# A change to a kernel

A Trainium2 kernel in raw Bass. Each change is traced through the code before it is run; then its result is given, and at the end why.

## The inputs

The reference program's inputs, by name, type and shape:

~~~text
x: float32 [8, 128, 512]
ctx_4096: float32 [8, 128, 512]
L0_attn_w_in: float32 [1284, 512]
L0_attn_conv_w: float32 [768, 4]
L0_attn_conv_b: float32 [768]
L0_attn_A_log: float32 [4]
L0_attn_D: float32 [4]
L0_attn_dt_bias: float32 [4]
L0_attn_w_out: float32 [512, 512]
L0_attn_ln1_w: float32 [512]
L0_attn_ln2_w: float32 [512]
L0_attn_gate_w: float32 [1792, 512]
L0_attn_up_w: float32 [1792, 512]
L0_attn_down_w: float32 [512, 1792]
L0_ffn_W_up: float32 [512, 512]
L0_ffn_gate_w: float32 [4, 512]
L0_ffn_expert_bias: float32 [4]
L0_ffn_lora_A: float32 [4, 8, 512]
L0_ffn_lora_B: float32 [4, 512, 8]
~~~

## The kernel

This version passes the check below. Parts that the changes do not touch are left out, as marked.

~~~python
from contextlib import ExitStack
import concourse.bass as bass
from concourse import mybir
F32 = mybir.dt.float32
F32R = mybir.dt.float32r
BF16 = mybir.dt.bfloat16
ALU = mybir.AluOpType
ACT = mybir.ActivationFunctionType
AX = mybir.AxisListType
LN_EXP = "natural_log_exp_and_others"
P = 128
D = 512
DC = D // P
B = 8
L = 128
TOK = B * L
HALF = TOK // 2
HB = B // 2
H = 4
INTER = 1792
NM = INTER // P
E = 4
RANK = 8
EPS = 1e-5
FUTURE = 1e30
CH = 1024
N_IN = 11
N_CONV = 6
IN_CHUNKS = (N_IN + 1) // 2
OUT_CHUNK = IN_CHUNKS
GU_CHUNK = OUT_CHUNK + 2
LOOP_CHUNK = GU_CHUNK + 2
N_CHUNKS = LOOP_CHUNK + 3 * (NM // 2)
RAW = 3
SEGS = ((0, 8), (8, 10), (10, 12), (12, 14))
END_SEGS = ((0, 7), (7, 8), (8, 9), (9, 10), (10, 14))
IN_ORDER = ((0, 0), (1, 0), (0, 1), (1, 1)) + tuple((m, hf) for m in range(2, N_IN) for hf in range(2))
N_CONST = 11
def raw_slot(n):
    return (n - LOOP_CHUNK) % RAW
def build(nc, x, ctx, ctxT, wstream, conv_w, conv_b, a_log, d_skip, dt_bias, ln1_w, ln2_w,
          gate_lora, expert_bias, lora_b, out):
    es = ExitStack()
    with es:
        def sb(name, shape, dt=F32):
            return es.enter_context(nc.sbuf_tensor(name, shape, dt))
        def sem(name):
            return es.enter_context(nc.semaphore(name))
# ... lines 49 to 52 left out
        x2S = cols[:, :, :, NM * P:NM * P + 2 * P]
# ... lines 54 to 71 left out
        future = spare[:, D:2 * D].rearrange("p (h q) -> p h q", h=H)
        ln1r = big[:, 13312:13824]
        ln2r = big[:, 13824:14336]
        hid = big[:, :].rearrange("p (t n) -> p t n", t=B)
        hn = tmp[:, 0:1024].rearrange("p (b n) -> p b n", b=2)
        acc = tmp[:, 1024:2048].rearrange("p (b n) -> p b n", b=2)
        dt_row = tmp[0:H, 2048:3072]
        sel = tmp[0:H, 3072:3584].rearrange("p (h q) -> p h q", h=H)
        u1 = tmp[:, 0:512]
        u2 = tmp[:, 512:1536].rearrange("p (b n) -> p b n", b=2)
        u3 = tmp[:, 1536:2048]
        qT = tmp[:, 2048:2560]
        x2T = tmp[:, 2560:3072]
        ex = tmp[:, 3072:3200]
        exT = tmp[:, 3200:3328]
        zm = tmp[:, 3328:3456]
        stats = tmp[:, 3456:3474].rearrange("p (k s) -> p k s", k=3)
        lg = tmp[:, 3488:3488 + 3 * E].rearrange("p (k e) -> p k e", k=3)
        idle = dec[:, 0, 0:2, :].bitcast(BF16)
        xb = sb("xb", [P, 2, P + 2 * H])
        ident = sb("ident", [P, P])
        identb = sb("identb", [P, P], BF16)
        ones = sb("ones", [H, P])
        small = sb("small", [P, 23])
        epsc = small[:, 0:1]
# ... lines 97 to 103 left out
        ga = sb("ga", [P, DC, E + E * RANK])
        zmT = sb("zmT", [3 * E * RANK, P], F32R)
        lbS = sb("lbS", [3 * E * RANK, D], F32R)
        eb = sb("eb", [P, E])
        codes = sb("codes", [P, E])
        ssq = sb("ssq", [P, 2, B])
        rst = sb("rst", [P, 2, B])
        mv = small[:, 17:23].rearrange("p (k s) -> p k s", k=3)
        lrs = small[:, 9:12]
        sm = small[:, 12:15]
        gm = small[:, 15:17]
        bank = [es.enter_context(nc.psum_tensor(f"bank{i}", [P, D], F32)) for i in range(8)]
        x_in = [sem(f"x_in{t}") for t in range(B)]
        const_in = sem("const_in")
        ln1_in = sem("ln1_in")
        raw_in = [sem(f"raw_in{i}") for i in range(RAW)]
        ctx_in = [sem(f"ctx_in{i}") for i in range(2)]
        stored = sem("stored")
        stored_u1 = sem("stored_u1")
        pool_setup = sem("pool_setup")
        zm_clear = sem("zm_clear")
        vec_setup = sem("vec_setup")
        idle_ok = sem("idle_ok")
        expa_ok = sem("expa_ok")
        w_hi = sem("w_hi")
        w_lo = sem("w_lo")
        ring_lo = sem("ring_lo")
        sq1, lr1, rs1, hn1 = sem("sq1"), sem("lr1"), sem("rs1"), sem("hn1")
        hT_ps, hT_hi, hT_lo = sem("hT_ps"), sem("hT_hi"), sem("hT_lo")
        ip_done, ip_used, z_done = sem("ip_done"), sem("ip_used"), sem("z_done")
        sp_step, sp_exp, sp_ln = sem("sp_step"), sem("sp_exp"), sem("sp_ln")
# ... lines 135 to 145 left out
        ln_u, ln_st, ln_mv, ln_log, ln_rs, ln_out = (
            [sem(f"ln{i}_{what}") for i in (1, 2, 3)] for what in ("u", "st", "mv", "log", "rs", "out"))
# ... lines 148 to 150 left out
        route_ps, lg_step, z_step, zm_ok = sem("route_ps"), sem("lg_step"), sem("z_step"), sem("zm_ok")
        zmT_ps, zmT_ok, ffn_ps = sem("zmT_ps"), sem("zmT_ok"), sem("ffn_ps")
        block = es.enter_context(nc.Block())
        def tok(b):
            return bass.ts(b, L)
        def token_cols(t, part):
            return colsT[:, t // HB, part, :, bass.ts(t % HB, P)]
        def half(hf):
            return bass.ts(hf, HALF)
        def blocks(ap):
            return ap.rearrange("p (c q) -> p c q", c=DC)
        def context(t):
            return (big[:, bass.ds(t * (NM * P), D)], big[:, bass.ds(t * (NM * P) + D, D)])
        @block.sync
        def _(sp):
            def load_chunk(n):
                sp.dma_start(raw[:, raw_slot(n), :], wstream[n]).then_inc(raw_in[raw_slot(n)], 16)
            for t in range(2):
                sp.dma_start(rows[:, t, :], x[t]).then_inc(x_in[t], 16)
            sp.dma_start(ln1r, ln1_w.partition_broadcast(P)).then_inc(ln1_in, 16)
            for t in range(2, HB):
                sp.dma_start(rows[:, t, :], x[t]).then_inc(x_in[t], 16)
            load_chunk(0)
            for dst, src in ((alog[:, :], a_log), (dtb[:, :], dt_bias), (cw[:, :, :], conv_w),
                             (cb[:, :], conv_b), (dsk[:, :], d_skip.partition_broadcast(P)),
                             (ln2r, ln2_w.partition_broadcast(P)), (ga[:, :, :], gate_lora),
                             *((lb[bass.ts(i, E * RANK), :], lora_b) for i in range(3)), (eb[:, :], expert_bias.partition_broadcast(P))):
                sp.dma_start(dst, src).then_inc(const_in, 16)
            for t in range(HB, B):
                sp.dma_start(rows[:, t, :], x[t]).then_inc(x_in[t], 16)
            load_chunk(1)
            load_chunk(2)
            for n in range(RAW, LOOP_CHUNK):
                sp.wait_ge(w_lo, n - RAW + 1)
                load_chunk(n)
            for i in range(RAW):
                sp.wait_ge(w_lo, LOOP_CHUNK + i - RAW + 1)
                load_chunk(LOOP_CHUNK + i)
            with sp.Fori(1, NM // 2) as j:
                chunks = [sp.snap(3 * j + (LOOP_CHUNK + i)) for i in range(RAW)]
                for i in range(RAW):
                    if i == 0:
                        sp.wait_ge(w_lo, j + LOOP_CHUNK)
                    else:
                        sp.wait_ge(ring_lo, 2 * j + (i - 2))
                    sp.dma_start(raw[:, i, :], wstream[bass.ds(chunks[i], 1)]
                                 .rearrange("a p n -> (a p) n")).then_inc(raw_in[i], 16)
            for t in range(B):
                sp.wait_ge(hid_lo, t + 1)
                if t >= 2:
                    sp.wait_ge(ctx_in[t % 2], 32 * (t // 2))
                keyT, key = context(t)
                sp.dma_start(keyT, ctxT[t]).then_inc(ctx_in[t % 2], 16)
                sp.dma_start(key, ctx[t]).then_inc(ctx_in[t % 2], 16)
            sp.wait_ge(stored, 16 * (B - 1))
            sp.wait_ge(stored_u1, 16)
        @block.gpsimd
        def _(pool):
            pool.memset(ident[:, :], 0.0).then_inc(pool_setup, 1)
            pool.memset(sel, 1.0).then_inc(pool_setup, 1)
            pool.wait_ge(pool_setup, 2)
            pool.affine_select(out=ident[:, :], in_=ident[:, :], compare_op=ALU.not_equal, fill=1.0,
                               base=0, pattern=[[-1, P]], channel_multiplier=1).then_inc(pool_setup, 1)
            pool.affine_select(out=sel, in_=sel, compare_op=ALU.is_equal, fill=0.0,
                               base=0, pattern=[[-1, H], [0, P]], channel_multiplier=1).then_inc(pool_setup, 1)
            pool.memset(future, 0.0).then_inc(pool_setup, 1)
            pool.wait_ge(pool_setup, 5)
            pool.tensor_copy(identb[:, :], ident[:, :]).then_inc(pool_setup, 1)
            pool.affine_select(out=future, in_=future, compare_op=ALU.is_ge, fill=FUTURE, base=0,
                               pattern=[[0, H], [1, L]], channel_multiplier=-1).then_inc(pool_setup, 1)
            for e in range(E):
                mm = pool.memset(codes[:, e:e + 1], float(E - e))
            mm.then_inc(pool_setup, 1)
            def lo_part(n, dst, hi):
                pool.wait_ge(w_hi, n + 1)
                pool.tensor_tensor(dst, raw[:, raw_slot(n), :], hi.bitcast(F32), ALU.subtract).then_inc(w_lo, 1)
            for n in range(IN_CHUNKS):
                lo_part(n, ringS[:, n % 2, 1, :], ringS[:, n % 2, 0, :])
                if n == 0:
                    pool.wait_ge(const_in, 16 * N_CONST)
                    pool.tensor_copy(lbS[:, :], lb[:, :]).then_inc(lb_ok, 1)
                    pool.wait_ge(lb_ok, 1)
                    third = slice(2 * E * RANK, 3 * E * RANK)
                    pool.tensor_tensor(lbS[third, :], lb[third, :], lbS[third, :].bitcast(F32), ALU.subtract) \
                        .then_inc(lb_ok, 1)
                    pool.wait_ge(lb_ok, 2)
            def skip(b):
                d = dec[:, b % 2, :, :]
                if b == 0:
                    pool.wait_ge(vec_setup, 2)
                pool.wait_ge(att_ok, H * (b + 1))
                pool.tensor_tensor(d, d, dI, ALU.add).then_inc(attd_ok, 1)
            def residual(b):
                pool.wait_ge(h_ok, b + 1)
                pool.tensor_tensor(rows[:, b, :], rows[:, b, :], acc[:, b % 2, :], ALU.add).then_inc(hx_ok, 1)
            skip(0)
            skip(1)
            for i in range(2):
                lo_part(OUT_CHUNK + i, wdS[:, 1, bass.ts(i, CH)], wdS[:, 0, bass.ts(i, CH)])
            for b in range(B + 1):
                if b + 2 < B:
                    skip(b + 2)
                if b >= 1:
                    residual(b - 1)
                if b == 4:
                    for i in range(2):
                        lo_part(GU_CHUNK + i, ringS[:, i, 1, :], ringS[:, i, 0, :])
            pool.memset(zm, 0.0).then_inc(zm_clear, 1)
            with pool.Fori(0, NM // 2) as j:
                pool.wait_ge(w_hi, 3 * j + (LOOP_CHUNK + 1))
                pool.tensor_tensor(wdS_t[:, bass.ds(j * CH + NM * D, CH)], raw[:, 0, :],
                                   wdS_t[:, bass.ds(j * CH, CH)].bitcast(F32), ALU.subtract).then_inc(w_lo, 1)
        N_DVE_IP = 2 + 2 * N_CONV
        IN_BANK = [2 + n % 6 if n <= N_DVE_IP else (7, 2, 3, 4)[(n - N_DVE_IP - 1) % 4] for n in range(2 * N_IN)]
        def conv_product(i):
            return IN_ORDER.index((1 + i // 2, i % 2))
        def three_pass(pe, ps, a_hi, a_lo, b_hi, b_lo, first, last):
            pe.matmul(ps, a_hi, b_lo, start=first, stop=False)
            pe.matmul(ps, a_hi, b_hi, start=False, stop=False)
            return pe.matmul(ps, a_lo, b_hi, start=False, stop=last)
        @block.tensor
        def _(pe):
            def turn_h(t):
                pe.wait_ge(hn1, t + 1)
                if t >= 2:
                    pe.wait_ge(hT_lo, t - 1)
                for c in range(DC):
                    mm = pe.transpose(bank[t % 2][:, bass.ts(c, P)], hn[:, t % 2, bass.ts(c, P)], ident[:, :])
                mm.then_inc(hT_ps, 1)
            def in_proj(n, parts=1, part=0):
                m, hf = IN_ORDER[n]
# ... lines 282 to 297 left out
                if part == parts - 1:
                    mm.then_inc(ip_done, 1)
            def scores_of(b):
                pe.wait_ge(cs_ok, b + 1)
# ... lines 302 to 317 left out
            def y_of(b):
                pe.wait_ge(attd_ok, b + 1)
                pe.wait_ge(xb_ok, b + 1)
                if b >= 1:
                    pe.wait_ge(y_gated, b)
                else:
                    pe.wait_ge(z_done, 6)
                pe.matmul(bank[7][:, :], xb[:, b % 2, 0:P], dec[:, b % 2, :, :], start=True, stop=True) \
                    .then_inc(y_ps, 1)
# ... lines 327 to 337 left out
            def turn_h2(b, bk):
                pe.wait_ge(hn2, b + 1)
                if b >= 1:
                    pe.wait_ge(h2_lo, b if bk == 4 else B - 2)
                for c in range(DC):
                    mm = pe.transpose(bank[bk][:, bass.ts(c, P)], acc[:, b % 2, bass.ts(c, P)], ident[:, :])
                mm.then_inc(h2_ps, 1)
            def gate_up(par, hf):
                for g in range(2):
                    for c in range(DC):
                        col = g * D + c * P
                        mm = three_pass(pe, bank[4 * par + 2 * hf + g][:, :],
                                        ringS[:, par, 0, col:col + P], ringS[:, par, 1, col:col + P],
                                        colsT[:, hf, 0, c, :], colsT[:, hf, 1, c, :], c == 0, c == DC - 1)
                mm.then_inc(gu_done, 1)
            def keep_warm(count):
                for _ in range(count):
                    pe.matmul(bank[7][:, :], idle[:, 0, 0:P], idle, start=True, stop=True)
            WARM = (4, 4, 2, 2, 2)
# ... lines 357 to 405 left out
            with pe.Fori(1, NM // 2) as j:
                for hf in range(2):
                    for par in range(2):
# ... lines 409 to 411 left out
                        gate_up(par, hf)
            def down(t, par, seg, first_use, segs=SEGS):
                k0, k1 = segs[seg]
                if k0 == 0:
                    pe.wait_ge(hid_lo, t + 1)
                    if not first_use:
                        pe.wait_ge(ln_u[0], t - 1)
                for k in range(k0, k1):
                    mm = three_pass(pe, bank[par][:, :], hidS[:, par, 0, bass.ts(k, P)],
                                    hidS[:, par, 1, bass.ts(k, P)], wdS[:, 0, bass.ts(k, D)],
                                    wdS[:, 1, bass.ts(k, D)], k == 0, k == NM - 1)
                if k1 == NM:
                    mm.then_inc(down_ps, 1)
            def turn_x1(t):
                pe.wait_ge(ln_out[0], t + 1)
                for c in range(DC):
                    mm = pe.transpose(bank[2][:, bass.ts(c, P)], u1[:, bass.ts(c, P)], ident[:, :])
                mm.then_inc(q_ps, 1)
            def attend(t, par):
                pe.wait_ge(q_ok, t + 1)
                pe.wait_ge(ctx_in[par], 16 * (t + 2 - par))
                keyT, _ = context(t)
                for c in range(DC):
                    mm = pe.matmul(bank[4][:, 0:P], qT[:, bass.ts(c, P)], blocks(keyT)[:, c, :],
                                   start=(c == 0), stop=(c == DC - 1))
                mm.then_inc(sc_ps, 1)
            def turn_ex(t):
                pe.wait_ge(ex_ok, t + 1)
                pe.transpose(bank[4][:, P:2 * P], ex, ident[:, :]).then_inc(exT_ps, 1)
            def mix(t):
                pe.wait_ge(exT_ok, t + 1)
                _, key = context(t)
                pe.matmul(bank[5][:, :], exT, key, start=True, stop=True).then_inc(pv_ps, 1)
            def turn_x2(t, par):
                pe.wait_ge(ln_out[1], t + 1)
                for c in range(DC):
                    mm = pe.transpose(bank[3][:, bass.ts(c, P)], u2[:, par, bass.ts(c, P)], ident[:, :])
                mm.then_inc(x2_ps, 1)
            def route(t):
                pe.wait_ge(x2_ok, t + 1)
                for c in range(DC):
                    mm = pe.matmul(bank[7][:, 0:E + E * RANK], x2T[:, bass.ts(c, P)], ga[:, c, :],
                                   start=(c == 0), stop=(c == DC - 1))
                mm.then_inc(route_ps, 1)
            def base(t, first_use=False):
                pe.wait_ge(x2_lo, t + 1)
                if first_use:
                    pe.wait_ge(ring_lo, NM)
                else:
                    pe.wait_ge(ln_u[2], t)
                for c in range(DC):
                    b_, q = c // 2, bass.ts(c % 2, P)
                    three_pass(pe, bank[6][:, :], x2S[:, b_, 0, q], x2S[:, b_, 1, q],
                               ringS[:, c // 2, 0, bass.ts(c % 2, D)], ringS[:, c // 2, 1, bass.ts(c % 2, D)],
                               c == 0, False)
            def turn_z(t):
                pe.wait_ge(zm_ok, t + 1)
                pe.transpose(bank[7][:, P:2 * P], zm, ident[:, :]).then_inc(zmT_ps, 1)
            def lora(t):
                pe.wait_ge(zmT_ok, t + 1)
                pe.matmul(bank[6][:, :], zmT[:, :], lbS[:, :], start=False, stop=True).then_inc(ffn_ps, 1)
            def tail(t, par, d=True, a=True, f=True, first_d=False, first_f=False):
                if d:
                    down(t, par, 0, first_d)
                if a:
                    turn_x1(t - 1)
                if f:
                    turn_x2(t - 2, par)
                if d:
                    down(t, par, 1, first_d)
                if a:
                    attend(t - 1, 1 - par)
                if f:
                    route(t - 2)
                    base(t - 2, first_f)
                if a:
                    turn_ex(t - 1)
                if d:
                    down(t, par, 2, first_d)
                if f:
                    turn_z(t - 2)
                if a:
                    mix(t - 1)
                if d:
                    down(t, par, 3, first_d)
                if f:
                    lora(t - 2)
# ... lines 499 to 516 left out
            down(last, 1, 4, False, END_SEGS)
            route(last - 2)
            base(last - 2)
            turn_x2(last - 1, 0)
            turn_x1(last)
            turn_z(last - 2)
            attend(last, 1)
            lora(last - 2)
            turn_ex(last)
            route(last - 1)
            mix(last)
            base(last - 1)
            turn_z(last - 1)
            lora(last - 1)
            turn_x2(last, 1)
            route(last)
            base(last)
            turn_z(last)
            lora(last)
        @block.scalar
        def _(act):
            def hi_part(n, dst):
                landed = sum(raw_slot(i) == raw_slot(n) for i in range(n + 1))
                act.wait_ge(raw_in[raw_slot(n)], 16 * landed)
                act.activation(dst, raw[:, raw_slot(n), :], ACT.Copy).then_inc(w_hi, 1)
            def ring_hi(n):
                if n >= 2:
                    act.wait_ge(ip_done, 4 * (n - 1))
                hi_part(n, ringS[:, n % 2, 0, :])
            def squares(i, t, src, squared):
                act.activation(sq_out, src, ACT.Square, accum_out=ssq[:, i, t:t + 1]).then_inc(squared, 1)
            def rms(i, t0, t1, squared, logged, done):
                r = rst[:, i, t0:t1]
                act.wait_ge(squared, t1)
                act.activation(r, ssq[:, i, t0:t1], ACT.Ln, bias=epsc[:, :], scale=1.0 / D).then_inc(logged, t1 - t0)
                act.wait_ge(logged, t1)
                act.activation(r, r, ACT.Exp, scale=-0.5).then_inc(done, t1 - t0)
            def norm1(t0, t1):
                for t in range(t0, t1):
                    act.wait_ge(x_in[t], 16)
                    if t:
                        act.wait_ge(sq1, t)
                    squares(0, t, rows[:, t, :], sq1)
                if t0 == 0:
                    act.wait_ge(vec_setup, 1)
                rms(0, t0, t1, sq1, lr1, rs1)
            def hi_of_hT(t):
                act.wait_ge(hT_ps, t + 1)
                act.activation(token_cols(t, 0), blocks(bank[t % 2][:, :]), ACT.Copy).then_inc(hT_hi, 1)
            def softplus(hf):
                v = negcs[:, half(hf)]
                act.wait_ge(sp_step, 3 * (hf + 1))
                act.activation(v, v, ACT.Exp).then_inc(sp_exp, 1)
                act.wait_ge(sp_exp, hf + 1)
                act.activation(v, v, ACT.Ln, bias=onec[0:H, :]).then_inc(sp_ln, 1)
            def conv_last_tap(i):
                m, n = i // 2, conv_product(i)
                act.wait_ge(ip_done, n + 1)
                if i >= 2:
                    act.wait_ge(cv_done, i - 1)
                act.activation(acc[:, i % 2, :], bank[IN_BANK[n]][:, :], ACT.Identity,
                               bias=cb[:, m:m + 1], scale=cw[:, m, 3:4]).then_inc(cv_init, 1)
            def conv_silu(i):
                m, hf = i // 2, i % 2
                act.wait_ge(cv_tap, 3 * (i + 1))
                dst = xT[:, half(hf)] if m == 0 else bT[:, half(hf)] if m == 1 else cT[:, m - 2, half(hf)]
                act.activation(dst, acc[:, i % 2, :], ACT.Silu).then_inc(cv_done, 1)
            def z_silu(i):
                n = N_DVE_IP + i
                act.wait_ge(ip_done, n + 1)
                if i == 0:
                    act.wait_ge(lb_ok, 2)
                act.activation(szT[:, i // 2, half(i % 2)], bank[IN_BANK[n]][:, :], ACT.Silu).then_inc(z_done, 1)
            def decay(b):
                act.wait_ge(s1_done, b + 1)
                if b >= 2:
                    act.wait_ge(y_ps, b - 1)
                act.activation(xb[:, b % 2, :], bank[5][:, 0:P + 2 * H], ACT.Copy).then_inc(xb_ok, 1)
                act.wait_ge(xb_ok, b + 1)
                for h in range(H):
                    act.activation(dec[:, b % 2, h, :], bank[b % 2][:, bass.ts(h, L)], ACT.Exp,
                                   bias=xb[:, b % 2, P + h:P + h + 1], scale=-1.0).then_inc(dec_exp, 1)
            def hi_of_y(b):
                act.wait_ge(y_gated, b + 1)
                act.activation(token_cols(b, 0), blocks(hn[:, b % 2, :]), ACT.Copy).then_inc(y_hi, 1)
            def norm2(b):
                act.wait_ge(h_ok, b + 1)
                squares(1, b, acc[:, b % 2, :], sq2)
                rms(1, b, b + 1, sq2, lr2, rs2)
            def hi_of_h2(b, bk):
                act.wait_ge(h2_ps, b + 1)
                act.activation(token_cols(b, 0), blocks(bank[bk][:, :]), ACT.Copy).then_inc(h2_hi, 1)
            act.preload_act_table_set(LN_EXP)
            norm1(0, 2)
# ... lines 611 to 622 left out
            act.wait_ge(const_in, 16 * N_CONST)
            act.activation(expa[:, :], alog[:, :], ACT.Exp).then_inc(expa_ok, 1)
            softplus(0)
            softplus(1)
# ... lines 627 to 657 left out
            hi_of_h2(B - 1, 7)
            def sg(v, par, hf, first_use):
                act.wait_ge(gu_done, v + 1)
                if not first_use:
                    act.wait_ge(hid_ok, v - 1)
                act.activation(hn[:, par, :], bank[4 * par + 2 * hf][:, :], ACT.Silu).then_inc(sg_ok, 1)
            landed = [sum(raw_slot(n) == i for n in range(LOOP_CHUNK)) for i in range(RAW)]
            def loop_hi(j, i, dst):
                act.wait_ge(raw_in[i], 16 * j + 16 * (landed[i] + 1))
                act.activation(dst, raw[:, i, :], ACT.Copy).then_inc(w_hi, 1)
            def pair(j, first_use, last=False):
                sg(4 * j, 0, 0, first_use)
                sg(4 * j + 1, 1, 0, first_use)
                loop_hi(j, 0, wdS_t[:, bass.ds(j * CH, CH)])
                if last:
                    act.wait_ge(hid_ok, 2 * NM - 2)
                    act.activation(hidS[:, 0, 0, :], big[:, 0:NM * P], ACT.Copy).then_inc(hid_hi, 1)
                sg(4 * j + 2, 0, 1, False)
                loop_hi(j, 1, ringS[:, 0, 0, :])
                sg(4 * j + 3, 1, 1, False)
            pair(0, True)
            loop_hi(0, 2, ringS[:, 1, 0, :])
            with act.Fori(1, NM // 2 - 1) as j:
                pair(j, False)
                loop_hi(j, 2, ringS[:, 1, 0, :])
            pair(NM // 2 - 1, False, last=True)
            loop_hi(NM // 2 - 1, 2, ringS[:, 1, 0, :])
            def split_hid(t, par, first_use=False):
                if not first_use:
                    act.wait_ge(down_ps, t - 1)
                act.activation(hidS[:, par, 0, :], big[:, bass.ds(t * (NM * P), NM * P)], ACT.Copy) \
                    .then_inc(hid_hi, 1)
            def rstd(i, t):
                act.wait_ge(ln_mv[i], t + 1)
                act.activation(lrs[:, i:i + 1], mv[:, i, 1:2], ACT.Ln, bias=epsc[:, :]).then_inc(ln_log[i], 1)
                act.wait_ge(ln_log[i], t + 1)
                act.activation(lrs[:, i:i + 1], lrs[:, i:i + 1], ACT.Exp, scale=-0.5).then_inc(ln_rs[i], 1)
            def store(t, u=u3, done=stored):
                act.wait_ge(ln_out[2], t + 1)
                act.dma_start(out[bass.ds(t, 1)].rearrange("a p n -> (a p) n"), u).then_inc(done, 16)
            def copy_q(t):
                act.wait_ge(q_ps, t + 1)
                act.activation(qT, bank[2][:, :], ACT.Copy).then_inc(q_ok, 1)
            def copy_x2(t):
                act.wait_ge(x2_ps, t + 1)
                act.activation(x2T, bank[3][:, :], ACT.Copy).then_inc(x2_ok, 1)
            def exp_scores(t):
                act.wait_ge(mx_ok, t + 1)
                act.activation(ex, bank[4][:, 0:P], ACT.Exp, bias=sm[:, 0:1], accum_out=sm[:, 1:2]) \
                    .then_inc(ex_ok, 1)
                act.wait_ge(exT_ps, t + 1)
                act.activation(exT, bank[4][:, P:2 * P], ACT.Copy).then_inc(exT_ok, 1)
            def copy_z(t):
                act.wait_ge(zmT_ps, t + 1)
                act.activation(zmT[:, :], bank[7][0:3 * E * RANK, P:2 * P], ACT.Copy).then_inc(zmT_ok, 1)
            def tail(t, par, a=True, f=True, g=True, split=True, first_split=False):
                if a:
                    rstd(0, t - 1)
                if g:
                    rstd(2, t - 3)
                if split:
                    split_hid(t + 1, 1 - par, first_split)
                if a:
                    copy_q(t - 1)
                if f:
                    copy_x2(t - 2)
                if g:
                    store(t - 3)
                if a:
                    exp_scores(t - 1)
                if f:
                    copy_z(t - 2)
                if a:
                    rstd(1, t - 1)
# ... lines 732 to 741 left out
            rstd(2, last - 3)
            copy_q(last - 1)
            copy_x2(last - 2)
            store(last - 3)
            exp_scores(last - 1)
            rstd(1, last - 1)
            rstd(0, last)
            copy_x2(last - 1)
            copy_q(last)
            copy_z(last - 2)
            exp_scores(last)
            rstd(1, last)
            rstd(2, last - 2)
            copy_z(last - 1)
            store(last - 2)
            copy_x2(last)
            rstd(2, last - 1)
            store(last - 1, u1, stored_u1)
            copy_z(last)
            rstd(2, last)
            store(last)
        @block.vector
        def _(v):
            v.memset(epsc[:, :], EPS)
            v.memset(idle, 0.0).then_inc(idle_ok, 1)
            v.memset(ones[:, :], 1.0)
            v.memset(onec[:, :], 1.0).then_inc(vec_setup, 1)
            def norm1(t):
                v.wait_ge(rs1, t + 1)
                if t == 0:
                    v.wait_ge(ln1_in, 16)
                if t >= 2:
                    v.wait_ge(hT_ps, t - 1)
                v.scalar_tensor_tensor(out=hn[:, t % 2, :], in0=rows[:, t, :], scalar=rst[:, 0, t:t + 1],
                                       in1=ln1r, op0=ALU.mult, op1=ALU.mult).then_inc(hn1, 1)
            def low(t, src, hi_ready, done):
                v.wait_ge(hi_ready, t + 1)
                v.tensor_tensor(token_cols(t, 1), blocks(src), token_cols(t, 0).bitcast(F32),
                                ALU.subtract).then_inc(done, 1)
            def low1(t):
                low(t, bank[t % 2][:, :], hT_hi, hT_lo)
# ... lines 783 to 788 left out
            def softplus_in(hf):
# ... lines 790 to 792 left out
                if hf == 0:
                    v.wait_ge(const_in, 16 * N_CONST)
                v.tensor_scalar(dt_row[:, half(hf)], n_ps, dtb[:, 0:1], 0.0, ALU.add, ALU.max).then_inc(sp_step, 1)
                v.tensor_scalar(dst, n_ps, dtb[:, 0:1], None, ALU.add).then_inc(sp_step, 1)
                v.wait_ge(sp_step, 3 * hf + 2)
                v.scalar_tensor_tensor(out=dst, in0=dst, scalar=-1.0, in1=dst, op0=ALU.mult, op1=ALU.min) \
                    .then_inc(sp_step, 1)
                v.sem_inc(ip_used, 1)
            def time_steps(hf):
                h_ = half(hf)
                v.wait_ge(sp_ln, hf + 1)
                v.tensor_tensor(dt_row[:, h_], dt_row[:, h_], negcs[:, h_], ALU.add).then_inc(dt_ok, 1)
                v.wait_ge(dt_ok, hf + 1)
                v.wait_ge(expa_ok, 1)
                v.tensor_scalar(negcs[:, h_], dt_row[:, h_], expa[:, 0:1], None, ALU.mult).then_inc(a_ok, 1)
                v.wait_ge(a_ok, hf + 1)
                for b in range(HB * hf, HB * (hf + 1)):
                    v.tensor_tensor_scan(negcs[:, tok(b)], ones[:, :], negcs[:, tok(b)], 0.0,
                                         ALU.mult, ALU.add).then_inc(cs_ok, 1)
            def conv_taps(i):
                m = i // 2
# ... lines 814 to 816 left out
                for s in range(1, 4):
                    if s > 1:
                        v.wait_ge(cv_tap, 3 * i + s - 1)
                    v.scalar_tensor_tensor(out=dst[:, :, s:L], in0=src[:, :, 0:L - s],
                                           scalar=cw[:, m, 3 - s:4 - s], in1=dst[:, :, s:L],
                                           op0=ALU.mult, op1=ALU.add).then_inc(cv_tap, 1)
                v.wait_ge(cv_tap, 3 * i + 3)
                v.sem_inc(ip_used, 1)
# ... lines 825 to 832 left out
            for h in range(H):
                mm = v.tensor_scalar(dI[:, h, :], ident[:, :], dsk[:, h:h + 1], None, ALU.mult)
            mm.then_inc(vec_setup, 1)
            time_steps(1)
            def att(b):
                v.wait_ge(dec_exp, H * (b + 1))
                for h in range(H):
                    v.scalar_tensor_tensor(out=dec[:, b % 2, h, :], in0=bank[6][:, bass.ts(h, L)],
                                           scalar=xb[:, b % 2, P + H + h:P + H + h + 1],
                                           in1=dec[:, b % 2, h, :], op0=ALU.mult, op1=ALU.mult).then_inc(att_ok, 1)
            def gate_y(b):
                v.wait_ge(y_ps, b + 1)
                if b == 0:
                    v.wait_ge(z_done, 2 * H)
                v.tensor_tensor(blocks(hn[:, b % 2, :]), blocks(bank[7][:, :]), szT[:, :, tok(b)], ALU.mult) \
                    .then_inc(y_gated, 1)
            def add_h(b):
                v.wait_ge(op_done, b + 1)
                if b >= 2:
                    v.wait_ge(h2_ps, b - 1)
                v.tensor_tensor(acc[:, b % 2, :], bank[2 + b % 2][:, :], rows[:, b, :], ALU.add).then_inc(h_ok, 1)
            def norm2(b):
                v.wait_ge(rs2, b + 1)
                v.wait_ge(hx_ok, b + 1)
                v.scalar_tensor_tensor(out=acc[:, b % 2, :], in0=acc[:, b % 2, :], scalar=rst[:, 1, b:b + 1],
                                       in1=ln2r, op0=ALU.mult, op1=ALU.mult).then_inc(hn2, 1)
            att(0)
            att(1)
# ... lines 861 to 875 left out
            def hidden(n, m, par, hf):
                dst = hid[:, HB * hf:HB * (hf + 1), bass.ds(m * P, P)]
                v.wait_ge(sg_ok, n + 1)
                v.tensor_tensor(dst, blocks(hn[:, par, :]), blocks(bank[4 * par + 2 * hf + 1][:, :]), ALU.mult) \
                    .then_inc(hid_ok, 1)
            def ring_low(j, par):
                v.wait_ge(w_hi, 3 * j + (LOOP_CHUNK + par + 2))
                v.tensor_tensor(ringS[:, par, 1, :], raw[:, par + 1, :], ringS[:, par, 0, :].bitcast(F32),
                                ALU.subtract).then_inc(ring_lo, 1)
            def pair(j, last=False):
                hidden(4 * j, 2 * j, 0, 0)
                hidden(4 * j + 1, 2 * j + 1, 1, 0)
                if last:
                    v.wait_ge(hid_hi, 1)
                    v.tensor_tensor(hidS[:, 0, 1, :], big[:, 0:NM * P], hidS[:, 0, 0, :].bitcast(F32),
                                    ALU.subtract).then_inc(hid_lo, 1)
                hidden(4 * j + 2, 2 * j, 0, 1)
                ring_low(j, 0)
                hidden(4 * j + 3, 2 * j + 1, 1, 1)
            with v.Fori(0, NM // 2 - 1) as j:
                pair(j)
                ring_low(j, 1)
            pair(NM // 2 - 1, last=True)
            ring_low(NM // 2 - 1, 1)
            def split_hid(t, par):
                v.wait_ge(hid_hi, t + 1)
                v.tensor_tensor(hidS[:, par, 1, :], big[:, bass.ds(t * (NM * P), NM * P)],
                                hidS[:, par, 0, :].bitcast(F32), ALU.subtract).then_inc(hid_lo, 1)
            def moments(i, t, u):
                v.wait_ge(ln_u[i], t + 1)
                v.bn_stats(stats[:, i, :], u).then_inc(ln_st[i], 1)
                v.wait_ge(ln_st[i], t + 1)
                v.bn_aggr(mv[:, i, :], stats[:, i, :]).then_inc(ln_mv[i], 1)
            def normed(i, t, u):
                v.wait_ge(ln_rs[i], t + 1)
                v.tensor_scalar(u, u, mv[:, i, 0:1], lrs[:, i:i + 1], ALU.subtract, ALU.mult).then_inc(ln_out[i], 1)
            def route(t):
                v.wait_ge(route_ps, t + 1)
                v.tensor_tensor(lg[:, 0, :], bank[7][:, 0:E], eb[:, :], ALU.add).then_inc(lg_step, 1)
                v.wait_ge(lg_step, 5 * t + 1)
                v.tensor_reduce(gm[:, 0:1], lg[:, 0, :], AX.X, ALU.max).then_inc(lg_step, 1)
                v.wait_ge(lg_step, 5 * t + 2)
                v.scalar_tensor_tensor(out=lg[:, 1, :], in0=lg[:, 0, :], scalar=gm[:, 0:1], in1=codes[:, :],
                                       op0=ALU.is_equal, op1=ALU.mult).then_inc(lg_step, 1)
                v.wait_ge(lg_step, 5 * t + 3)
                v.tensor_reduce(gm[:, 1:2], lg[:, 1, :], AX.X, ALU.max).then_inc(lg_step, 1)
                v.wait_ge(lg_step, 5 * t + 4)
                v.tensor_scalar(lg[:, 2, :], lg[:, 1, :], gm[:, 1:2], None, ALU.is_equal).then_inc(lg_step, 1)
                v.wait_ge(lg_step, 5 * t + 5)
                er = E * RANK
                z = zm[:, 3 * er:4 * er]
                v.tensor_tensor(z.rearrange("p (e r) -> p e r", e=E),
                                bank[7][:, E:E + er].rearrange("p (e r) -> p e r", e=E),
                                lg[:, 2, :].unsqueeze(2).broadcast_to([P, E, RANK]), ALU.mult).then_inc(z_step, 1)
                v.wait_ge(z_step, 2 * t + 1)
                v.tensor_copy(zm[:, 0:4 * er].rearrange("p (a b r) -> p a b r", a=2, b=2)[:, :, 0, :].bitcast(F32R),
                              z.unsqueeze(1).broadcast_to([P, 2, er])).then_inc(z_step, 1)
                v.wait_ge(z_step, 2 * t + 2)
                v.tensor_tensor(zm[:, er:2 * er].bitcast(F32R), z, zm[:, 0:er], ALU.subtract).then_inc(zm_ok, 1)
            def add_mlp(t, par):
                v.wait_ge(down_ps, t + 1)
                v.tensor_tensor(u1, bank[par][:, :], rows[:, bass.ds(t, 1), :].rearrange("p a n -> p (a n)"),
                                ALU.add).then_inc(ln_u[0], 1)
            def add_ffn(t, par, u=u3, first_use=False, stored_tiles=None):
                v.wait_ge(ffn_ps, t + 1)
                if not first_use:
                    v.wait_ge(stored, 16 * (t if stored_tiles is None else stored_tiles))
                v.tensor_tensor(u, bank[6][:, :], u2[:, par, :], ALU.add).then_inc(ln_u[2], 1)
            def split_x2(t):
                v.wait_ge(x2_ok, t + 1)
                src = x2T.rearrange("p (b n) -> p b n", b=2)
                v.tensor_copy(x2S[:, :, 0, :], src).then_inc(x2_hi, 1)
                v.wait_ge(x2_hi, t + 1)
                v.tensor_tensor(x2S[:, :, 1, :], src, x2S[:, :, 0, :].bitcast(F32), ALU.subtract).then_inc(x2_lo, 1)
            def row_max(t):
                v.wait_ge(sc_ps, t + 1)
                v.tensor_reduce(sm[:, 0:1], bank[4][:, 0:P], AX.X, ALU.max, negate=True).then_inc(mx_ok, 1)
            def add_attention(t, par):
                v.wait_ge(ex_ok, t + 1)
                v.reciprocal(sm[:, 2:3], sm[:, 1:2]).then_inc(rinv_ok, 1)
                v.wait_ge(rinv_ok, t + 1)
                v.wait_ge(pv_ps, t + 1)
                v.scalar_tensor_tensor(out=u2[:, par, :], in0=bank[5][:, :], scalar=sm[:, 2:3], in1=u1,
                                       op0=ALU.mult, op1=ALU.add).then_inc(ln_u[1], 1)
            def tail(t, par, a=True, f=True, g=True, split=True, first_g=False):
                if a:
                    add_mlp(t - 1, 1 - par)
                    moments(0, t - 1, u1)
                if g:
                    add_ffn(t - 3, 1 - par, first_use=first_g)
                    moments(2, t - 3, u3)
                if a:
                    normed(0, t - 1, u1)
                if g:
                    normed(2, t - 3, u3)
                if f:
                    split_x2(t - 2)
                if a:
                    row_max(t - 1)
                if split:
                    split_hid(t + 1, 1 - par)
                if f:
                    route(t - 2)
                if a:
                    add_attention(t - 1, 1 - par)
                    moments(1, t - 1, u2[:, 1 - par, :])
                    normed(1, t - 1, u2[:, 1 - par, :])
            v.wait_ge(zm_clear, 1)
            tail(0, 0, a=False, f=False, g=False)
            tail(1, 1, f=False, g=False)
            tail(2, 0, g=False)
            tail(3, 1, first_g=True)
            tail(4, 0)
            with v.Fori(2, B // 2 - 1) as j:
                tail(2 * j + 1, 1)
                tail(2 * j + 2, 0)
            last = B - 1
            add_mlp(last - 1, 0)
            moments(0, last - 1, u1)
            add_ffn(last - 3, 0)
            moments(2, last - 3, u3)
            normed(0, last - 1, u1)
            normed(2, last - 3, u3)
            split_x2(last - 2)
            row_max(last - 1)
            add_attention(last - 1, 0)
            moments(1, last - 1, u2[:, 0, :])
            normed(1, last - 1, u2[:, 0, :])
            add_mlp(last, 1)
            moments(0, last, u1)
            normed(0, last, u1)
            route(last - 2)
            row_max(last)
            split_x2(last - 1)
            add_ffn(last - 2, 1)
            add_attention(last, 1)
            moments(1, last, u2[:, 1, :])
            moments(2, last - 2, u3)
            route(last - 1)
            normed(1, last, u2[:, 1, :])
            normed(2, last - 2, u3)
            add_ffn(last - 1, 0, u=u1, first_use=True)
            split_x2(last)
            moments(2, last - 1, u1)
            route(last)
            normed(2, last - 1, u1)
            add_ffn(last, 1, stored_tiles=last - 1)
            moments(2, last, u3)
            normed(2, last, u3)
def kernel(**inputs):
    import numpy as np
    from concourse import bacc
    from concourse.bass_utils import run_bass_kernel_spmd
    get = {k.replace("L0_", ""): np.asarray(v) for k, v in inputs.items()}
    def stationary(wT):
        return wT.reshape(DC, P, -1, P).transpose(2, 1, 0, 3).reshape(-1, P, D)
    w_inT = get["attn_w_in"].T
    inner = H * P
    dt_block = np.zeros((D, P), w_inT.dtype)
    dt_block[:, 0:H] = w_inT[:, 2 * inner + 2 * P:]
    in_blocks = stationary(np.concatenate([dt_block, w_inT[:, inner:2 * inner + 2 * P], w_inT[:, 0:inner],
                                           np.zeros((D, P), w_inT.dtype)], axis=1))
    gate, up = (stationary(get[k].T) for k in ("attn_gate_w", "attn_up_w"))
    def pairs(blocks):
        return blocks.reshape(-1, 2, P, D).transpose(0, 2, 1, 3).reshape(-1, P, CH)
    w_in = pairs(in_blocks)
    w_gu = np.concatenate([gate, up], axis=2)
    w_out, w_down, w_base = (pairs(get[k].T.reshape(-1, P, D)) for k in ("attn_w_out", "attn_down_w", "ffn_W_up"))
    ring = np.concatenate([w_gu, w_base])
    loop = [c for j in range(NM // 2) for c in (w_down[j], ring[2 * j + 2], ring[2 * j + 3])]
    wstream = np.concatenate([w_in, w_out, ring[0:2], np.stack(loop)])
    gate_lora = np.concatenate([get["ffn_gate_w"], get["ffn_lora_A"].reshape(E * RANK, D)]).T
    ctx = get["ctx_4096"]
    ins = {
        "x": get["x"], "ctx": ctx,
        "ctxT": ctx.transpose(0, 2, 1).reshape(B, DC, P, L).transpose(0, 2, 1, 3).reshape(B, P, D),
        "wstream": wstream,
        "conv_w": get["attn_conv_w"].reshape(N_CONV, P, 4).transpose(1, 0, 2),
        "conv_b": get["attn_conv_b"].reshape(N_CONV, P).T,
        "a_log": get["attn_A_log"].reshape(H, 1), "d_skip": get["attn_D"],
        "dt_bias": get["attn_dt_bias"].reshape(H, 1), "ln1_w": get["attn_ln1_w"], "ln2_w": get["attn_ln2_w"],
        "gate_lora": gate_lora.reshape(DC, P, -1).transpose(1, 0, 2), "expert_bias": get["ffn_expert_bias"],
        "lora_b": get["ffn_lora_B"].transpose(0, 2, 1).reshape(E * RANK, D),
    }
    nc = bacc.Bacc("TRN2", target_bir_lowering=False, num_devices=1)
    arrays, args = {}, []
    for name, a in ins.items():
        arrays[name] = np.ascontiguousarray(a)
        args.append(nc.dram_tensor(name, a.shape, F32, kind="ExternalInput").ap())
    args.append(nc.dram_tensor("out", (B, L, D), F32, kind="ExternalOutput").ap())
    build(nc, *args)
    r = run_bass_kernel_spmd(nc, [arrays], core_ids=[0])
    return r.results[0]["out"]
~~~

## The check

Each version is built for the chip and then run in the instruction-level simulator with its race detector on. The run must end, and the outputs must be finite and agree with the reference within bounds. A version can fail by a data race, a semaphore race, a deadlock, NaN or inf, wrong values, a read of memory that it has not written, or a refusal by the build. The simulator fills memory that was never written with NaN and refuses most reads of bytes that still belong to an earlier tile.

## Change 1, to the kernel above

~~~diff
--- before.py
+++ after.py
@@ -81,6 +81,7 @@
         u2 = tmp[:, 512:1536].rearrange("p (b n) -> p b n", b=2)
         u3 = tmp[:, 1536:2048]
         qT = tmp[:, 2048:2560]
+        u_last = qT
         x2T = tmp[:, 2560:3072]
         ex = tmp[:, 3072:3200]
         exT = tmp[:, 3200:3328]
@@ -119,7 +120,6 @@
         raw_in = [sem(f"raw_in{i}") for i in range(RAW)]
         ctx_in = [sem(f"ctx_in{i}") for i in range(2)]
         stored = sem("stored")
-        stored_u1 = sem("stored_u1")
         pool_setup = sem("pool_setup")
         zm_clear = sem("zm_clear")
         vec_setup = sem("vec_setup")
@@ -202,8 +202,7 @@
                 keyT, key = context(t)
                 sp.dma_start(keyT, ctxT[t]).then_inc(ctx_in[t % 2], 16)
                 sp.dma_start(key, ctx[t]).then_inc(ctx_in[t % 2], 16)
-            sp.wait_ge(stored, 16 * (B - 1))
-            sp.wait_ge(stored_u1, 16)
+            sp.wait_ge(stored, 16 * B)
         @block.gpsimd
         def _(pool):
             pool.memset(ident[:, :], 0.0).then_inc(pool_setup, 1)
@@ -453,23 +452,23 @@
                     mm = pe.matmul(bank[7][:, 0:E + E * RANK], x2T[:, bass.ts(c, P)], ga[:, c, :],
                                    start=(c == 0), stop=(c == DC - 1))
                 mm.then_inc(route_ps, 1)
-            def base(t, first_use=False):
+            def base(t, first_use=False, bk=6):
                 pe.wait_ge(x2_lo, t + 1)
                 if first_use:
                     pe.wait_ge(ring_lo, NM)
-                else:
+                elif bk == 6:
                     pe.wait_ge(ln_u[2], t)
                 for c in range(DC):
                     b_, q = c // 2, bass.ts(c % 2, P)
-                    three_pass(pe, bank[6][:, :], x2S[:, b_, 0, q], x2S[:, b_, 1, q],
+                    three_pass(pe, bank[bk][:, :], x2S[:, b_, 0, q], x2S[:, b_, 1, q],
                                ringS[:, c // 2, 0, bass.ts(c % 2, D)], ringS[:, c // 2, 1, bass.ts(c % 2, D)],
                                c == 0, False)
             def turn_z(t):
                 pe.wait_ge(zm_ok, t + 1)
                 pe.transpose(bank[7][:, P:2 * P], zm, ident[:, :]).then_inc(zmT_ps, 1)
-            def lora(t):
+            def lora(t, bk=6):
                 pe.wait_ge(zmT_ok, t + 1)
-                pe.matmul(bank[6][:, :], zmT[:, :], lbS[:, :], start=False, stop=True).then_inc(ffn_ps, 1)
+                pe.matmul(bank[bk][:, :], zmT[:, :], lbS[:, :], start=False, stop=True).then_inc(ffn_ps, 1)
             def tail(t, par, d=True, a=True, f=True, first_d=False, first_f=False):
                 if d:
                     down(t, par, 0, first_d)
@@ -526,13 +525,13 @@
             route(last - 1)
             mix(last)
             base(last - 1)
+            turn_x2(last, 1)
             turn_z(last - 1)
+            route(last)
             lora(last - 1)
-            turn_x2(last, 1)
-            route(last)
-            base(last)
+            base(last, bk=0)
             turn_z(last)
-            lora(last)
+            lora(last, bk=0)
         @block.scalar
         def _(act):
             def hi_part(n, dst):
@@ -687,14 +686,15 @@
                     act.wait_ge(down_ps, t - 1)
                 act.activation(hidS[:, par, 0, :], big[:, bass.ds(t * (NM * P), NM * P)], ACT.Copy) \
                     .then_inc(hid_hi, 1)
-            def rstd(i, t):
+            def rstd(i, t, slot=None):
+                k = i if slot is None else slot
                 act.wait_ge(ln_mv[i], t + 1)
-                act.activation(lrs[:, i:i + 1], mv[:, i, 1:2], ACT.Ln, bias=epsc[:, :]).then_inc(ln_log[i], 1)
+                act.activation(lrs[:, k:k + 1], mv[:, k, 1:2], ACT.Ln, bias=epsc[:, :]).then_inc(ln_log[i], 1)
                 act.wait_ge(ln_log[i], t + 1)
-                act.activation(lrs[:, i:i + 1], lrs[:, i:i + 1], ACT.Exp, scale=-0.5).then_inc(ln_rs[i], 1)
-            def store(t, u=u3, done=stored):
+                act.activation(lrs[:, k:k + 1], lrs[:, k:k + 1], ACT.Exp, scale=-0.5).then_inc(ln_rs[i], 1)
+            def store(t, u=u3):
                 act.wait_ge(ln_out[2], t + 1)
-                act.dma_start(out[bass.ds(t, 1)].rearrange("a p n -> (a p) n"), u).then_inc(done, 16)
+                act.dma_start(out[bass.ds(t, 1)].rearrange("a p n -> (a p) n"), u).then_inc(stored, 16)
             def copy_q(t):
                 act.wait_ge(q_ps, t + 1)
                 act.activation(qT, bank[2][:, :], ACT.Copy).then_inc(q_ok, 1)
@@ -751,15 +751,15 @@
             copy_z(last - 2)
             exp_scores(last)
             rstd(1, last)
+            copy_x2(last)
+            copy_z(last - 1)
             rstd(2, last - 2)
-            copy_z(last - 1)
             store(last - 2)
-            copy_x2(last)
+            copy_z(last)
             rstd(2, last - 1)
-            store(last - 1, u1, stored_u1)
-            copy_z(last)
-            rstd(2, last)
-            store(last)
+            rstd(2, last, slot=0)
+            store(last - 1, u1)
+            store(last, u_last)
         @block.vector
         def _(v):
             v.memset(epsc[:, :], EPS)
@@ -901,14 +901,16 @@
                 v.wait_ge(hid_hi, t + 1)
                 v.tensor_tensor(hidS[:, par, 1, :], big[:, bass.ds(t * (NM * P), NM * P)],
                                 hidS[:, par, 0, :].bitcast(F32), ALU.subtract).then_inc(hid_lo, 1)
-            def moments(i, t, u):
+            def moments(i, t, u, slot=None):
+                k = i if slot is None else slot
                 v.wait_ge(ln_u[i], t + 1)
-                v.bn_stats(stats[:, i, :], u).then_inc(ln_st[i], 1)
+                v.bn_stats(stats[:, k, :], u).then_inc(ln_st[i], 1)
                 v.wait_ge(ln_st[i], t + 1)
-                v.bn_aggr(mv[:, i, :], stats[:, i, :]).then_inc(ln_mv[i], 1)
-            def normed(i, t, u):
+                v.bn_aggr(mv[:, k, :], stats[:, k, :]).then_inc(ln_mv[i], 1)
+            def normed(i, t, u, slot=None):
+                k = i if slot is None else slot
                 v.wait_ge(ln_rs[i], t + 1)
-                v.tensor_scalar(u, u, mv[:, i, 0:1], lrs[:, i:i + 1], ALU.subtract, ALU.mult).then_inc(ln_out[i], 1)
+                v.tensor_scalar(u, u, mv[:, k, 0:1], lrs[:, k:k + 1], ALU.subtract, ALU.mult).then_inc(ln_out[i], 1)
             def route(t):
                 v.wait_ge(route_ps, t + 1)
                 v.tensor_tensor(lg[:, 0, :], bank[7][:, 0:E], eb[:, :], ALU.add).then_inc(lg_step, 1)
@@ -936,11 +938,11 @@
                 v.wait_ge(down_ps, t + 1)
                 v.tensor_tensor(u1, bank[par][:, :], rows[:, bass.ds(t, 1), :].rearrange("p a n -> p (a n)"),
                                 ALU.add).then_inc(ln_u[0], 1)
-            def add_ffn(t, par, u=u3, first_use=False, stored_tiles=None):
+            def add_ffn(t, par, u=u3, bk=6, stored_tiles=None):
                 v.wait_ge(ffn_ps, t + 1)
-                if not first_use:
-                    v.wait_ge(stored, 16 * (t if stored_tiles is None else stored_tiles))
-                v.tensor_tensor(u, bank[6][:, :], u2[:, par, :], ALU.add).then_inc(ln_u[2], 1)
+                if stored_tiles is not None:
+                    v.wait_ge(stored, 16 * stored_tiles)
+                v.tensor_tensor(u, bank[bk][:, :], u2[:, par, :], ALU.add).then_inc(ln_u[2], 1)
             def split_x2(t):
                 v.wait_ge(x2_ok, t + 1)
                 src = x2T.rearrange("p (b n) -> p b n", b=2)
@@ -962,7 +964,7 @@
                     add_mlp(t - 1, 1 - par)
                     moments(0, t - 1, u1)
                 if g:
-                    add_ffn(t - 3, 1 - par, first_use=first_g)
+                    add_ffn(t - 3, 1 - par, stored_tiles=None if first_g else t - 3)
                     moments(2, t - 3, u3)
                 if a:
                     normed(0, t - 1, u1)
@@ -992,7 +994,7 @@
             last = B - 1
             add_mlp(last - 1, 0)
             moments(0, last - 1, u1)
-            add_ffn(last - 3, 0)
+            add_ffn(last - 3, 0, stored_tiles=last - 3)
             moments(2, last - 3, u3)
             normed(0, last - 1, u1)
             normed(2, last - 3, u3)
@@ -1007,21 +1009,21 @@
             route(last - 2)
             row_max(last)
             split_x2(last - 1)
-            add_ffn(last - 2, 1)
+            add_ffn(last - 2, 1, stored_tiles=last - 2)
             add_attention(last, 1)
             moments(1, last, u2[:, 1, :])
+            normed(1, last, u2[:, 1, :])
+            route(last - 1)
             moments(2, last - 2, u3)
-            route(last - 1)
-            normed(1, last, u2[:, 1, :])
+            split_x2(last)
             normed(2, last - 2, u3)
-            add_ffn(last - 1, 0, u=u1, first_use=True)
-            split_x2(last)
+            route(last)
+            add_ffn(last - 1, 0, u=u1)
             moments(2, last - 1, u1)
-            route(last)
+            add_ffn(last, 1, u=u_last, bk=0)
+            moments(2, last, u_last, slot=0)
             normed(2, last - 1, u1)
-            add_ffn(last, 1, stored_tiles=last - 1)
-            moments(2, last, u3)
-            normed(2, last, u3)
+            normed(2, last, u_last, slot=0)
 def kernel(**inputs):
     import numpy as np
     from concourse import bacc
~~~

### Trace

1. The hunks in order.
   - `u_last = qT` aliases tmp[:, 2048:2560].
   - `stored_u1` is removed. SP now ends on `stored` >= 128.
   - PE `base` and `lora` take `bk`. The `ln_u[2]` wait applies only to bank 6.
   - The PE ending has turn_x2(7), turn_z(6), route(7), lora(6), base(7, bank 0), turn_z(7), lora(7, bank 0).
   - ACT `rstd` takes a slot (`mv`, `lrs`), and `store` always uses `stored`.
   - The ACT ending has copy_x2(7), copy_z(6), rstd(2,5), store(5), copy_z(7), rstd(2,6), rstd(2,7,slot 0), store(6,u1), store(7,qT).
   - DVE `moments` and `normed` take a slot. `add_ffn` takes `bk` and an explicit `stored_tiles`.
   - The DVE ending moves normed(1,7) ahead of route(6), and moves split_x2(7) and route(7) earlier. Tile 7 uses qT, bank 0 and slot 0.

2. Counts on `stored`. In `tail`, `stored_tiles=None if first_g else t - 3` gives no wait at t=3, 16 at t=4 and 32 at t=5. These equal the old 16*t of the tile handed over. The ending gives add_ffn(4) 64 and add_ffn(5) 80. Can store(5) help meet 80? It waits `ln_out[2]` >= 6, which needs normed(2,5), later on DVE than add_ffn(5). So only stores 0..4 can contribute, and 80 is their full sum. Stores 5, 6 and 7 may be in flight together, but the only remaining wait is 128, the sum of all eight. The old wait at 96, which needed a separate semaphore for u1, is gone. This closes.

3. Output buffers. add_ffn(6) writes u1. Its last readers are turn_x1(7) on PE and add_attention(7) on DVE. add_attention(7) waits `pv_ps` >= 8, from mix(7), which follows turn_x1(7) on PE. add_ffn(7) writes qT, whose last writer is copy_q(7) and last reader is attend(7). It waits `ffn_ps` >= 8 from lora(7), later on PE than attend(7), and the Trainium skill's TensorE page says matmuls complete in program order. attend(7) itself waited `q_ok` >= 8, so the ACT write is ordered too. u3 for tile 5 is not rewritten. This closes.

4. Bank 0 for tile 7. Its earlier contents are down(6,0), read by add_mlp(6,0) on DVE. base(7) waits `x2_lo` >= 8. DVE itself waited `ln_u[0]` >= 7 in moments(0,6), long before split_x2(7). down(7) uses bank 1. The first matmul has start=True and lora(7) has start=False, so accumulation is proper. add_ffn(6) reads bank 6 while PE works on bank 0, which are different banks. `ln_u[2]` still protects bank 6 in base(6), at >= 6. This closes.

5. Slot 0. moments(2,7,slot=0) writes stats[0] and mv[0], then lrs[0] is written by ACT. The previous readers are the bn_aggr of moments(0,7) and normed(0,7) on DVE and the rstd(0,7) Ln and Exp on ACT, all before. Slot 2 keeps tile 6 until normed(2,6). `ln_rs[2]` reaches 7 then 8, and `ln_out[2]` reaches 7 then 8, so stores 6 and 7 each wait for their own tile. mv[2] is written by moments(2,6) after normed(2,5). This closes.

6. Can the new orders form a cycle?
   - turn_x2(7) waits `ln_out[1]` >= 8. DVE reaches normed(1,7) before route(6), and ACT has rstd(1,7) before copy_x2(7).
   - turn_z(6) waits `zm_ok` 7, from DVE route(6), which needs only route(6) on PE, already issued.
   - route(7) waits `x2_ok` 8, from copy_x2(7), fed by turn_x2(7).
   - DVE split_x2(7) needs the same. normed(2,5) needs rstd(2,5), after copy_z(6), which needs turn_z(6).
   - DVE route(7) needs PE route(7). add_ffn(6) needs lora(6), which needs copy_z(6).
   - lora(7) needs copy_z(7), after store(5), which needs normed(2,5).
   No cycle.

7. Buffers across the moved calls. copy_x2(7) overwrites x2T after `x2_ps` 8. turn_x2(7) follows route(6) and base(6) on PE, and base(6) waited `x2_lo` 7, so both readers of x2T are done. split_x2(7) overwrites x2S after base(6) by the same chain. DVE route(7) overwrites zm after `route_ps` 8, and PE route(7) follows turn_z(6). zmT is overwritten by copy_z(7) after turn_z(7), which follows lora(6). All close.

8. Bank 7 has three users: PE `route` writes columns 0:36, PE `turn_z` writes 128:256, and ACT `copy_z` reads `bank[7][0:3 * E * RANK, P:2 * P]`, partitions 0..95. Before the change, turn_z(6) was followed by lora(6), whose `pe.wait_ge(zmT_ok, t + 1)` demands 7, so copy_z(6) had finished before route(7) touched the bank. The tail keeps the same shape: turn_z, lora, then the next route. For tile 5 the ending also has turn_z(5), attend(7), lora(5), then route(6).

9. Now PE runs turn_z(6), route(7), lora(6). Does anything else hold route(7) until copy_z(6) is finished? Its only wait is `x2_ok` >= 8. ACT issues copy_x2(7) before copy_z(6), so the eighth `x2_ok` increment comes from an instruction ahead of the read. Program order on PE orders turn_z(6) before route(7), but says nothing of ACT. copy_z(6) starts on `zmT_ps` 7, posted when turn_z(6) completes, just when PE is free to start the four matmuls of route(7). No semaphore path leads from copy_z(6) to route(7), since `zmT_ok` 7 is first waited on in lora(6), after it.

10. Do disjoint columns rescue it? The Trainium skill's PSUM page says a TensorE write and a ScalarE read of one bank and quadrant at the same time collide even at disjoint columns, that the chip does not arbitrate, and that the reader may get wrong data. `route` writes all 128 partitions and copy_z reads partitions 0..95, so three quadrants overlap. The bytes are disjoint, and the bit clearing of route(7) leaves the data of turn_z(6). The fault is therefore the bank conflict, not an overwrite.

11. The same gap extends to DVE: route(7) there reads bank 7 after `route_ps` 8, which also does not imply copy_z(6) finished. After lora(6), turn_z(7) is safe against copy_z(6), and its `zm_ok` 8 wait orders it after the DVE reads.

12. Weighing. The stored counts, qT reuse, bank 0 reuse, slots and progress all close. One fault remains: route(7) on PE and copy_z(6) on ACT use bank 7 with nothing ordering them, and both become ready at the completion of turn_z(6). The forecast is a data race reported as a PSUM bank conflict. The residual doubt is whether the detector treats disjoint columns of a bank as a conflict.

Verdict before the run: it fails with a data race (chance of passing: 14 in 100).

### Result

The version failed with a data race.

~~~text
PsumBankConflict: PSUM bank conflict (core 0): Activation READ(bank7) and the earlier PE WRITE(bank7) both use PSUM bank 7, partitions 0-31, and nothing orders them: the earlier instruction is PE instruction #1827 and engine Activation is only synchronized with PE instructions through #1823.
Prior Instruction I-1824 :  PE Matmult out=[dt.float32@bank7_set:[[512, 128], [1, 36]]] in=[dt.float32@ga_set+108:[[144, 128], [1, 36]], dt.float32@tmp_set+2944:[[3584, 128], [1, 128]]] start_tensor_calc=False stop_tensor_calc=True tile_size=(128, 128) tile_position=(0, 0)  update:S[route_ps]++1
Current Instruction I-2416 : ACT Activation wait:S[zmT_ps]>=7 out=[dt.float32r@zmT_set:[[128, 96], [1, 128]]] in=[dt.float32@bank7_set+128:[[512, 96], [1, 128]], 0, 1, 0] func=ActivationFunctionType.Copy  update:S[zmT_ok]++1
~~~

## Trying a fix

Steps 9 and 10 found it: ACT's `wait:S[zmT_ps]>=7` read is copy_z(6), ordered with PE only through #1823, while PE #1827, `update:S[route_ps]++1`, ends the early route(7). Bank 7 needs `zmT_ok` >= 7 before route(7); lora(6) already waits for that, so it should come first.

~~~diff
--- before.py
+++ after.py
@@ -528,6 +528,6 @@
             turn_x2(last, 1)
             turn_z(last - 1)
+            lora(last - 1)
             route(last)
-            lora(last - 1)
             base(last, bk=0)
             turn_z(last)
~~~

lora(6) waits `zmT_ok` >= 7, so route(7) and the DVE reads behind `route_ps` 8 now follow copy_z(6). No cycle appears: copy_z(6) needs turn_z(6) and copy_x2(7), whose producers PE issues before lora(6). No count changes, and lora(6) uses bank 6. Bank 0, qT and slot 0 keep their orders; a second hidden conflict in the rearranged ending is the remaining risk, and it looks small. Chance of passing: 91 in 100.

The patched version passed the check.

The run confirms that `lora(last - 1)` ahead of `route(last)` cures the conflict, and no second fault appeared; the patched version was not run on a chip. The "now" of the forecast's "now follow" holds only for PE route(7): the DVE reads already followed copy_z(6), through `ln_rs[2]` >= 6. Given up is the moved-up route(7): it can no longer overlap copy_z(6), while `turn_x2(last, 1)` stays early. The printed lines show another place to mend: with `copy_z(last - 1)` ahead of `copy_x2(last)` on ACT, the wait of route(7) for `x2_ok` >= 8 would order it after copy_z(6). That was not run.

## Why change 1 failed

The deciding rule is in the Trainium skill's PSUM page: two engines on one bank and quadrant need an order even at different addresses. Before the change that order came from the wait inside `lora(last - 1)`, which stood ahead of `route(last)`, and also from ACT, where `copy_z(last - 1)` stood ahead of `copy_x2(last)`, whose `x2_ok` increment `route(last)` waits for. The change took away both. By that page a chip would be harmed if the accesses overlapped: an error is raised and the read may return wrong data. Not run on a chip.

The trace in hindsight. The forecast of the trace was right. Step 9 decided it, and step 10 supplied the bank rule. Step 8 is false in "Bank 7 has three users": DVE `route` also reads columns 0:36, as step 11 itself uses. Step 6 is false in "needs only route(6) on PE": DVE's own order also puts route(6) behind `normed(1, last, ...)`, hence behind `rstd(1, last)`; no cycle follows, and the patched version ran to its end. The result settles step 12's doubt: disjoint columns of one bank are reported. Step 11 is false in "The same gap extends to DVE": DVE `route(7)` follows `normed(2, 5)`, whose `ln_rs[2]` >= 6 comes from `rstd(2, 5)`, which ACT runs after `copy_z(6)`, so those DVE reads were ordered after that copy even in the failing version.

To carry over. When a call is moved ahead of one that waits on another engine, check whether that wait also kept the moved call's PSUM bank free of the other engine's accesses, counting whole bank and quadrant rather than columns. When calls are swapped on the other engine, check whether a semaphore that comes from the later one also stood for the earlier one.
